# A change to a kernel

A Trainium2 kernel in raw Bass. Each change is traced through the code before it is run; then its result is given, and at the end why.

## The inputs

From the reference program:

~~~python
kernel_name = 'mk_adaln_d2_jaxref_r4_4a64d1'
~~~

The reference program's inputs, by name, type and shape:

~~~text
L0_attn_x: float32 [4, 2048, 256]
L0_attn_W_qk: float32 [512, 256]
L0_attn_b_qk: float32 [512]
L0_attn_lepe_w: float32 [256, 1, 3]
L0_attn_lepe_b: float32 [256]
L0_ffn_Win: float32 [256, 64]
L0_ffn_bin_: float32 [64]
L0_ffn_W1: float32 [64, 16]
L0_ffn_b1: float32 [64, 16]
L0_ffn_W2: float32 [64, 16]
L0_ffn_b2: float32 [64]
L0_ffn_Wout: float32 [64, 256]
L0_ffn_bout: float32 [256]
L0_c: float32 [4, 256]
L0_wmod: float32 [256, 1536]
L1_attn_Wq: float32 [256, 256]
L1_attn_Wk: float32 [256, 256]
L1_attn_Wv: float32 [256, 256]
L1_attn_Wp: float32 [256, 256]
L1_attn_bp: float32 [256]
L1_ffn_w_gate: float32 [704, 256]
L1_ffn_w_up: float32 [704, 256]
L1_ffn_w_down: float32 [256, 704]
L1_c: float32 [4, 256]
L1_wmod: float32 [256, 1536]
~~~

## The kernel

This version passes the check below. Parts that the changes do not touch are left out, as marked.

~~~python
from contextlib import ExitStack, contextmanager
import numpy as np
import concourse.bass as bass
from concourse import mybir
F32 = mybir.dt.float32
BF16 = mybir.dt.bfloat16
ALU = mybir.AluOpType
ACT = mybir.ActivationFunctionType
AX_X = mybir.AxisListType.X
P = 128
B, N, D = 4, 2048, 256
C = D // P
TB = N // P
T = B * TB
GT = 4
GN = GT * P
# ... lines 17 to 21 left out
FI = 704
FC = -(-FI // P)
QB = 16
LN_EPS = 1e-5
MAGIC = 4194304.0
SUB_ONE = 1.0 + 2.0 ** -21
SA, CA, GA, SB_, CB, GB_ = range(6)
class Tiles:
    def __init__(self, sem):
        self.sem = sem
    def start(self, eng):
        eng.sem_inc(self.sem, 2)
    def done(self, ins):
        ins.then_inc(self.sem, 1)
    def ready(self, eng, g):
        eng.wait_ge(self.sem, g + 3)
    def before(self, eng, g, n):
        eng.wait_ge(self.sem, g + 3 - n)
class Held:
    def __init__(self, eng, sem):
        self.eng, self.sem = eng, sem
    def __call__(self):
        self.eng.sem_inc(self.sem, 1)
class Order:
    def __init__(self, eng, sem):
        self.eng, self.sem, self.base, self.n = eng, sem, 0, 0
    def __call__(self, ins):
        ins.then_inc(self.sem, 1)
        self.n += 1
        self.eng.wait_ge(self.sem, self.base + self.n)
    @contextmanager
    def loop(self, count, steps):
        base, n = self.base, self.n
        with self.eng.Fori(0, count) as i:
            self.base, self.n = base + (i * steps + n), 0
            yield i
            assert self.n == steps, (self.n, steps)
        self.base, self.n = base, n + count * steps
def pipelined(order, count, stages, unroll=2):
    lags = [lag for lag, _ in stages]
    head = unroll * (-(-(max(lags) + 1) // unroll))
    steps = [0] * len(stages)
    def step(s, python_s):
        for k, (lag, f) in enumerate(stages):
            if python_s is None or lag <= python_s < count + lag:
                before = order.n
                f(s - lag, (step.parity - lag) % unroll)
                steps[k] = order.n - before
    for s in range(head):
        step.parity = s
        step(s, s)
    trips = (count - head) // unroll
    if trips > 0:
        with order.loop(trips, unroll * sum(steps)) as i:
            for u in range(unroll):
                step.parity = u
                step(i * unroll + (head + u), None)
# ... lines 79 to 84 stand in the diff
        f(k, 1)
class Core:
    def __init__(self, nc, ctx, dram):
        self.nc, self.ctx, self.dram = nc, ctx, dram
        self.x = self.sb("x", [P, T, D])
        self.mod = self.sb("mod", [P, B, 6, D])
        self.gateT = self.sb("gateT", [P, C, B])
        self.ident = self.sb("ident", [P, P])
        self.ones3 = self.sb("ones3", [3, GN], BF16)
        self.part = self.sb("part", [3, 2])
# ... lines 95 to 100 stand in the diff
    def sem(self, name):
        return self.ctx.enter_context(self.nc.semaphore(name))
    def tiles(self, name):
        return Tiles(self.sem(name))
def split3(order, core, src, out, hi, rest):
    dve = order.eng
    order(dve.tensor_copy(hi, src))
    order(dve.scalar_tensor_tensor(rest, hi, core.part[:, 0:1], src, ALU.mult, ALU.add))
# ... lines 109 to 115 stand in the diff
            ins = dve.bn_stats(st[:, b * TB + t, :], core.x[:, b * TB + t, :])
            ins.then_inc(order.sem, 1)
            order.n += 1
    dve.wait_ge(order.sem, order.base + order.n)
    order(dve.tensor_tensor(core.mean[:, :], st[:, :, 1], st[:, :, 4], ALU.add))
    order(dve.tensor_tensor(core.rstd[:, :], st[:, :, 1], st[:, :, 4], ALU.subtract))
    order(dve.tensor_scalar(core.mean[:, :], core.mean[:, :], 0.5, None, ALU.mult))
    order(dve.tensor_tensor(core.rstd[:, :], core.rstd[:, :], core.rstd[:, :], ALU.mult))
    order(dve.tensor_tensor(st[:, :, 0], st[:, :, 2], st[:, :, 5], ALU.add))
    order(dve.tensor_scalar(core.rstd[:, :], core.rstd[:, :], 0.25, LN_EPS, ALU.mult, ALU.add))
    dve.scalar_tensor_tensor(st[:, :, 1], st[:, :, 0], 1.0 / D, core.rstd[:, :], ALU.mult, ALU.add
# ... lines 127 to 132 stand in the diff
def modulation(core, layer, cT, wmod):
    nc, L = core.nc, f"m{layer}_"
    with ExitStack() as ctx:
        c_sb = core.sb(L + "c", [P, C, B], ctx=ctx)
        s_sb = core.sb(L + "s", [P, C, B], ctx=ctx)
        c_all = core.sb(L + "c_all", [P, C, B, P], ctx=ctx)
        ones = core.sb(L + "ones", [P, P], ctx=ctx)
        w_sb = core.sb(L + "w", [P, C, 6 * D], ctx=ctx)
        sign = core.sb(L + "sign", [P, B, 2, D], ctx=ctx)
        sT = core.sb(L + "sT", [P, C, B], ctx=ctx)
        loaded, silu, spread, rows, copied, o_sem = (
            core.sem(L + n) for n in ("loaded", "silu", "spread", "rows", "copied", "order"))
        CW = 3 * D // 2
        block = ctx.enter_context(nc.Block())
        @block.sync
        def _(sp):
            sp.dma_start(c_sb[:, :, :], cT.rearrange("(k p) b -> p k b", p=P)).then_inc(loaded, 16)
            sp.dma_start(w_sb[:, :, :], wmod.rearrange("(k p) n -> p k n", p=P)).then_inc(loaded, 16)
            if layer == 0:
                sp.dma_start(core.ident[:, :], core.dram["ident"]).then_inc(loaded, 16)
                sp.dma_start(core.part[:, :], core.dram["part"]).then_inc(loaded, 16)
                for b in range(B):
                    sp.dma_start(core.x[:, b * TB:(b + 1) * TB, :], core.dram["L0_attn_x"][b].rearrange(
                        "(t p) d -> p t d", p=P)).then_inc(loaded, 16)
        @block.scalar
        def _(act):
            act.wait_ge(loaded, 128 if layer == 0 else 32)
            act.activation(s_sb[:, :, :], c_sb[:, :, :], ACT.Silu).then_inc(silu, 1)
        @block.tensor
        def _(pe):
# ... lines 163 to 181 left out
        def _(dve):
            order = Order(dve, o_sem)
# ... lines 184 to 186 left out
            dve.wait_ge(silu, 1)
# ... lines 188 to 213 left out
def modulated(order, core, b, t, scale, out, done):
    dve = order.eng
    g = b * TB + t
    order(dve.tensor_scalar(out, core.x[:, g, :], core.mean[:, bass.ds(g, 1)], core.rstd[:, bass.ds(g, 1)],
                            ALU.subtract, ALU.mult))
    done(dve.tensor_tensor(out, out, core.mod[:, b, scale, :], ALU.mult))
def attention0(core):
    nc, d = core.nc, core.dram
    with ExitStack() as ctx:
        sb = lambda name, shape, dt=F32: core.sb("a0_" + name, shape, dt, ctx)
        sem = lambda name: core.sem("a0_" + name)
        tiles = lambda name: core.tiles("a0_" + name)
# ... lines 226 to 235 left out
        norm = sb("norm", [P, 2, D])
        h = sb("h", [P, 2, C, P + 1])
        hT = sb("hT", [P, 2, C, P])
# ... lines 239 to 251 left out
        loaded, var_ready, std_ready, o_sem, o_act, bias_ready, sums_ready, rot1_done, rot1_copied, rot2_done, mix_ready, taps_ready = (
            sem(n) for n in ("loaded", "var_ready", "std_ready", "order", "act_order", "bias_ready", "sums_ready",
                             "rot1_done", "rot1_copied", "rot2_done", "mix_ready", "taps_ready"))
        h_scaled, h_ready, h_turned, hT_ready, hTb_ready, k_summed, k_exp, k_ready, kv_added = (
            tiles(n) for n in ("h_scaled", "h_ready", "h_turned", "hT_ready", "hTb_ready", "k_summed", "k_exp", "k_ready",
                               "kv_added"))
        q_summed, q_exp, q_ready, pe_ready, out_summed, x_ready = (
            tiles(n) for n in ("q_summed", "q_exp", "q_ready", "pe_ready", "out_summed", "x_ready"))
        ps = core.ps
# ... lines 261 to 269 left out
        def _(sp):
            sp.dma_start(w[:, :, :], d["W_qkT"].rearrange("(k p) n -> p k n", p=P)).then_inc(loaded, 16)
            sp.dma_start(rot[:, :, :, :], d["rot"]).then_inc(loaded, 16)
            sp.dma_start(block_mask[:, :], d["block_mask"]).then_inc(loaded, 16)
            sp.dma_start(head_mask[:, :], d["head_mask"]).then_inc(loaded, 16)
            for c in range(C):
                rows = slice(c * P, (c + 1) * P)
                sp.dma_start(lepe[:, c, 0:3], d["L0_attn_lepe_w"][rows].rearrange("p o n -> p (o n)")).then_inc(loaded, 16)
                sp.dma_start(lepe[:, c, 3:4], d["L0_attn_lepe_b"][rows].rearrange("(p a) -> p a", a=1)).then_inc(loaded, 16)
            sp.dma_start(b_row[:, :], d["L0_attn_b_qk"].rearrange("(a n) -> a n", a=1).broadcast_to([3, 2 * D])
                         ).then_inc(loaded, 16)
        @block.vector
        def _(dve):
            order = Order(dve, o_sem)
# ... lines 284 to 288 left out
            dve.wait_ge(loaded, 16 * LOADS)
# ... lines 290 to 294 left out
            def batch(b):
# ... lines 296 to 331 left out
                def residual(q, p):
                    for j in range(GT):
                        g, s = b * TB + q * GT + j, j % 2
                        out_summed.ready(dve, g)
                        order(dve.tensor_scalar(z[:, s, :, :], out_ps[s][:, :, P:P + HC], 1e-6, None, ALU.add))
                        order(dve.reciprocal(z[:, s, :, :], z[:, s, :, :]))
                        order(dve.tensor_tensor(
                            att[:, s, :].rearrange("p (c h e) -> p c h e", c=C, h=HC),
                            out_ps[s][:, :, 0:P].rearrange("p c (h e) -> p c h e", h=HC),
                            z[:, s, :, :].unsqueeze(3).to_broadcast([P, C, HC, HD]), ALU.mult))
                        order(dve.tensor_tensor(att[:, s, :], pe_ps[s], att[:, s, :], ALU.add))
                        x_ready.done(dve.tensor_tensor(core.x[:, g, :], core.x[:, g, :], att[:, s, :], ALU.add))
# ... lines 344 to 349 left out
        def _(pool):
            held = Held(pool, core.sem("a0_pool_turns"))
            for s in (h_ready, hTb_ready):
                s.start(pool)
            def batch(b):
                def shifted(t, p):
                    g = b * TB + t
                    h_scaled.ready(pool, g)
                    kv_added.before(pool, g, 2)
                    held()
                    h_ready.done(pool.tensor_tensor(h[:, p, :, 0:P], norm[:, p, :].rearrange("p (c n) -> p c n", c=C),
                                                    core.mod[:, b, SA, :].rearrange("p (c n) -> p c n", c=C), ALU.add))
                def kept(t, p):
                    g = b * TB + t
                    hT_ready.ready(pool, g)
                    held()
                    hTb_ready.done(pool.tensor_copy(hTb[:, :, bass.ds(t * P + 1, P)], hT[:, p, :, :]))
                pool.wait_ge(x_ready.sem, b * TB + 2)
                held()
                pipelined(Order(pool, None), TB, [(0, shifted), (1, kept)])
# ... lines 370 to 372 left out
        def _(act):
# ... lines 374 to 377 left out
            def batch(b):
# ... lines 379 to 406 left out
        def _(pe):
            for s in (h_turned, k_summed, kv_added, q_summed, out_summed):
                s.start(pe)
            pe.wait_ge(loaded, 16 * LOADS)
            pe.wait_ge(bias_ready, 1)
            def batch(b):
# ... lines 413 to 432 left out
                pe.wait_ge(x_ready.sem, b * TB + 2)
# ... lines 434 to 465 left out
def feedforward0(core):
    nc, d = core.nc, core.dram
    with ExitStack() as ctx:
        sb = lambda name, shape, dt=F32: core.sb("f0_" + name, shape, dt, ctx)
        sem = lambda name: core.sem("f0_" + name)
        tiles = lambda name: core.tiles("f0_" + name)
# ... lines 472 to 475 left out
        w_gated = sb("w_gated", [P, B, D])
# ... lines 477 to 479 left out
        norm = sb("norm", [P, 2, D])
        h = sb("h", [P, 2, GT, D])
        hT = sb("hT", [P, 2, C, GN])
        relu = sb("relu", [P, HALF, GN])
        gT = sb("gT", [P, 2, GN])
        loaded, var_ready, std_ready, o_sem, ready = (sem(n) for n in ("loaded", "var_ready", "std_ready", "order", "ready"))
        h_scaled, h_ready, h_turned, hT_ready, s_summed, relu_ready, g_ready, out_summed, x_ready = (
            tiles(n) for n in ("h_scaled", "h_ready", "h_turned", "hT_ready", "s_summed", "relu_ready", "g_ready",
                               "out_summed", "x_ready"))
        ps = core.ps
# ... lines 490 to 492 left out
        def _(sp):
            for half in range(2):
                rows, cols = slice(half * M0, (half + 1) * M0), slice(half * HALF, (half + 1) * HALF)
                sp.dma_start(w_in[:, :, rows], d["L0_ffn_Win"].rearrange("(k p) n -> p k n", p=P)).then_inc(loaded, 16)
                for dst, name in ((w1, "L0_ffn_W1"), (b1, "L0_ffn_b1"), (w2, "L0_ffn_W2")):
                    sp.dma_start(dst[rows, :], d[name][:, cols]).then_inc(loaded, 16)
                sp.dma_start(w_out[rows, :], d["L0_ffn_Wout"]).then_inc(loaded, 16)
            sp.wait_ge(ready, 1)
            sp.dma_start(b2[0:M0, :], d["L0_ffn_b2"].rearrange("(p a) -> p a", a=1)).then_inc(loaded, 16)
            for half in range(2):
                sp.dma_start(bin_row[:, half * M0:(half + 1) * M0],
                             d["L0_ffn_bin_"].rearrange("(a n) -> a n", a=1).broadcast_to([3, M0])).then_inc(loaded, 16)
            sp.dma_start(bo_row[:, :], d["L0_ffn_bout"].rearrange("(a n) -> a n", a=1).broadcast_to([3, D])).then_inc(loaded, 16)
        @block.vector
        def _(dve):
            order = Order(dve, o_sem)
# ... lines 509 to 511 left out
            dve.wait_ge(loaded, 16 * (LOADS + 2))
# ... lines 513 to 519 left out
            def batch(b):
# ... lines 521 to 537 left out
                def residual(q, p):
                    for j in range(GT):
                        g = b * TB + q * GT + j
                        out_summed.ready(dve, g)
                        x_ready.done(dve.tensor_tensor(core.x[:, g, :], ps[:, 4 + j % 2, 0:D], core.x[:, g, :], ALU.add))
# ... lines 543 to 546 left out
        def _(pool):
            held = Held(pool, core.sem("f0_pool_turns"))
            h_ready.start(pool)
            def batch(b):
                def shifted(q, p):
                    for j in range(GT):
                        g = b * TB + q * GT + j
                        h_scaled.ready(pool, g)
                        if j == 0:
                            h_turned.before(pool, b * GB + q, 2)
                        held()
                        h_ready.done(pool.tensor_tensor(h[:, p, j, :], norm[:, j % 2, :], core.mod[:, b, SB_, :], ALU.add))
                pipelined(Order(pool, None), GB, [(0, shifted)])
# ... lines 560 to 562 left out
        def _(act):
# ... lines 564 to 566 left out
            def batch(b):
                def turned(q, p):
                    G = b * GB + q
                    h_turned.ready(act, G)
                    s_summed.before(act, G, 2)
                    hT_ready.done(act.activation(hT[:, p, :, :], ps[:, 0:C, :], ACT.Copy))
                def expand(q, p):
                    G = b * GB + q
                    s_summed.ready(act, G)
                    for j in range(HALF):
                        if j == 0:
                            g_ready.before(act, G, 1)
                        relu_ready.done(act.activation(relu[:, j, :], ps[:, 2 + p, :], ACT.Relu,
                                                       bias=b1[:, j:j + 1], scale=w1[:, j:j + 1]))
                pipelined(Order(act, None), GB, [(0, turned), (1, expand)])
# ... lines 582 to 585 left out
        def _(pe):
# ... lines 587 to 589 left out
            def batch(b):
# ... lines 591 to 613 left out
                pe.wait_ge(x_ready.sem, b * TB + 2)
# ... lines 615 to 617 left out
def attention1(core):
# ... lines 619 to 665 left out
    with ExitStack() as ctx:
        sb = lambda name, shape, dt=F32: core.sb("a1_" + name, shape, dt, ctx)
        sem = lambda name: core.sem("a1_" + name)
        tiles = lambda name: core.tiles("a1_" + name)
# ... lines 670 to 672 left out
        w_gated = sb("w_gated", [P, C, D])
        bp_row, bp3 = sb("bp_row", [3, D]), sb("bp3", [3, B, D], BF16)
        norm = sb("norm", [P, 2, D])
# ... lines 676 to 687 left out
        with ExitStack() as early:
            eb = lambda name, shape, dt=F32: core.sb("a1_" + name, shape, dt, early)
            hT = eb("hT", [P, C, GN])
# ... lines 691 to 696 left out
        loaded, var_ready, std_ready, o_sem, ready, stored, gated = (
            sem(n) for n in ("loaded", "var_ready", "std_ready", "order", "ready", "stored", "gated"))
        h_scaled, h_ready, h_turned, hT_ready, qk_summed, part_hi, part_rest, part_mid, part_lo = (
            tiles(n) for n in ("h_scaled", "h_ready", "h_turned", "hT_ready", "qk_summed", "part_hi", "part_rest",
                               "part_mid", "part_lo"))
# ... lines 702 to 705 left out
        stacked, top_in = sem("stacked"), sem("top_in")
        oT_summed, oT_ready, out_summed, x_ready = (tiles(n) for n in ("oT_summed", "oT_ready", "out_summed", "x_ready"))
        ps = core.ps
# ... lines 709 to 712 left out
        def _(sp):
            for i, name in enumerate(("WqT", "WkT")):
                sp.dma_start(w_qk[:, :, i * D:(i + 1) * D], d[name].rearrange("(k p) n -> p k n", p=P)).then_inc(loaded, 16)
            sp.dma_start(w_v[:, :, :], d["WvT"].rearrange("(k p) n -> p k n", p=P)).then_inc(loaded, 16)
            sp.dma_start(w_p[:, :, :], d["WpT"].rearrange("(k p) n -> p k n", p=P)).then_inc(loaded, 16)
            sp.dma_start(bp_row[:, :], d["L1_attn_bp"].rearrange("(a n) -> a n", a=1).broadcast_to([3, D])).then_inc(loaded, 16)
            sp.wait_ge(ready, 1)
            held = Held(sp, core.sem("a1_queue_turns"))
            with sp.Fori(0, B) as b:
                for G in range(GB):
                    for i in range(2 * C):
# ... lines 724 to 726 left out
                        if n >= 1:
                            sp.wait_ge(stored, b * (16 * GB * 2 * C) + 16 * n)
                        held()
                        sp.dma_start(scratch[i // C, i % C, :, :, G * GN:(G + 1) * GN], parts[:, n % 2, :, :]).then_inc(stored, 16)
                sp.wait_ge(stored, b * (16 * GB * 2 * C) + 16 * GB * 2 * C)
# ... lines 732 to 763 left out
        def _(dve):
            order = Order(dve, o_sem)
# ... lines 766 to 770 left out
            dve.wait_ge(loaded, 16 * (LOADS - 1))
# ... lines 772 to 776 left out
            def batch(b):
                for c in range(C):
                    ins = dve.tensor_tensor(w_gated[:, c, :], w_p[:, c, :], core.mod[:, b, GA, :], ALU.mult)
                    order(ins) if c < C - 1 else ins.then_inc(gated, 1)
# ... lines 781 to 793 left out
                def step(kind, hd, r, index, s, slot):
# ... lines 795 to 825 left out
                def residual(t, p):
                    g = b * TB + t
                    out_summed.ready(dve, g)
                    x_ready.done(dve.tensor_tensor(core.x[:, g, :], ps[:, 2 + p, 0:D], core.x[:, g, :], ALU.add))
# ... lines 830 to 833 left out
        def _(pool):
            held = Held(pool, core.sem("a1_pool_turns"))
            for s in (h_ready, vh_ready):
                s.start(pool)
            def batch(b):
                def shifted(q, p):
                    for j in range(GT):
                        g = b * TB + q * GT + j
                        h_scaled.ready(pool, g)
                        h_turned.before(pool, g, 2)
                        held()
                        h_ready.done(pool.tensor_tensor(h[:, j % 2, :], norm[:, j % 2, :], core.mod[:, b, SA, :], ALU.add))
                def head_v(hd, p):
                    n = b * H + hd
                    if not (isinstance(hd, int) and hd < 2):
                        pv_summed.ready(pool, (n - 1) * TB - 1)
                    held()
                    vh_ready.done(pool.tensor_copy(vh[:, p, :, 0:HD], v_all[:, :, bass.ds(hd * HD, HD)]))
                pipelined(Order(pool, None), GB, [(0, shifted)])
                v_kept.ready(pool, b * TB + TB - 1)
                held()
                pipelined(Order(pool, None), H, [(0, head_v)])
# ... lines 856 to 860 left out
        def _(act):
# ... lines 862 to 864 left out
            def batch(b):
                vh_ready.ready(act, b * H - 1)
                def groups(q, p):
# ... lines 868 to 871 left out
                    for i in range(2 * C):
                        n = G * 2 * C + i
                        qk_summed.ready(act, n)
                        act.wait_ge(stored, (n - 1) * 16) if not (isinstance(q, int) and q == 0 and i < 2) else None
# ... lines 876 to 908 left out
        def _(pe):
            for s in (h_turned, qk_summed, v_summed, step_filled, scores, pv_summed, oT_summed, out_summed):
                s.start(pe)
            pe.wait_ge(loaded, 16 * (LOADS - 1))
            pe.wait_ge(ready, 1)
            def batch(b):
# ... lines 915 to 939 left out
                pe.wait_ge(x_ready.sem, b * TB + 2)
# ... lines 941 to 943 left out
                def step(kind, hd, r, index, s, slot):
# ... lines 945 to 988 left out
                def head(hd, r, first, plan):
                    s = 0
                    for t, now in enumerate(plan):
                        for q in range(GB):
# ... lines 993 to 998 left out
                            elif q < len(now) + (q > 1):
                                kind, offset, index = now[q - (q > 1)]
                                step(kind, hd + offset, r + offset, index, first + s, slot_of(r, s))
                                s += 1
                heads(Order(pe, None), 0, head)
                step("out", H - 1, H - 1, 0, H * STEPS - 1, 1)
                step_read.ready(pe, (b + 1) * (H * STEPS) - 1)
                pe.wait_ge(gated, b + 1)
                def turn(t, p):
                    oT_ready.before(pe, b * TB + t, 2)
                    for c in range(C):
                        ins = pe.transpose(ps[:, p, c * P:(c + 1) * P], o_tok[:, t, c * P:(c + 1) * P], core.ident[:, :])
                    oT_summed.done(ins)
                def outs(t, p):
                    g = b * TB + t
                    oT_ready.ready(pe, g)
                    x_ready.before(pe, g, 2)
                    for c in range(C):
                        pe.matmul(ps[:, 2 + p, 0:D], oT[:, p, c, :], w_gated[:, c, :], start=(c == 0), stop=False)
                    out_summed.done(pe.matmul(ps[:, 2 + p, 0:D], core.ones3[:, 0:P], bp3[:, b, :], start=False, stop=True))
                for t in range(TB):
                    turn(t, t % 2)
                    if t >= 1:
                        outs(t - 1, (t - 1) % 2)
                outs(TB - 1, (TB - 1) % 2)
            with pe.Fori(0, B) as b:
                batch(b)
def fp4_scale(order, x, amax, scale, inv):
    dve = order.eng
    order(dve.tensor_reduce(amax, x.rearrange("p (a e) -> p a e", e=QB), AX_X, ALU.max, apply_absolute_value=True))
    order(dve.tensor_scalar(scale, amax, 1.0 / 6.0, 1e-12, ALU.mult, ALU.max))
    order(dve.reciprocal(inv, scale))
# ... lines 1031 to 1041 stand in the diff
    nc, d = core.nc, core.dram
    with ExitStack() as ctx:
        sb = lambda name, shape, dt=F32: core.sb("f1_" + name, shape, dt, ctx)
# ... lines 1045 to 1080 stand in the diff
        def _(sp):
            for i, (name, r, m, n) in enumerate(W):
                if i:
                    sp.wait_ge(w_normed, i)
                sp.dma_start(w_raw[0:m, 0:n], d[name][r:r + m, :]).then_inc(loaded, 16)
            held = Held(sp, core.sem("f1_queue_turns"))
            with sp.Fori(0, B) as b:
                with sp.Fori(0, TB) as t:
                    x_ready.ready(sp, b * TB + t)
                    held()
                    sp.dma_start(out[b, bass.ds(t * P, P), :], core.x[:, b * TB + t, :]).then_inc(stored, 16)
# ... lines 1092 to 1099 stand in the diff
            for i, (name, r, m, n) in enumerate(W):
                act.wait_ge(w_normed, i + 1)
                act.activation(w_abs[0:m, 0:n], w_t[0:m, 0:n], ACT.Abs, scale=MAGIC).then_inc(w_abs_ready, 1)
                for k in range(0, n, P):
                    act.wait_ge(w_turned, turned + 1)
                    kk = min(P, n - k)
                    if n == D:
                        at = r + (FI if name == "L1_ffn_w_up" else 0)
                        dst = w_gu[:, k // P, at:at + m]
                    else:
# ... lines 1110 to 1153 stand in the diff
                    dve.wait_ge(w_turned, turned)
                fp4_round(order, w_t[0:m, 0:n], w_abs[0:m, 0:n], ht[0:m, 0, 0:n], hq[0:m, 0, 0:n], sc,
                          lambda ins: ins.then_inc(w_quant, 1))
# ... lines 1157 to 1207 stand in the diff
                s.start(pe)
            turned = 0
            for i, (name, r, m, n) in enumerate(W):
                pe.wait_ge(w_quant, i + 1)
                for k in range(0, n, P):
                    kk = min(P, n - k)
                    if turned >= 2:
                        pe.wait_ge(w_kept, turned - 1)
# ... lines 1216 to 1253 stand in the diff
    cos, sin = np.cos(theta), np.sin(theta)
    rot = np.zeros((P, C, 2, P), np.float32)
    for i in range(half):
        c, r = 2 * i // P, 2 * i % P
        m = np.array([[cos[i], -sin[i]], [sin[i], cos[i]]], np.float32)
        rot[r:r + 2, c, 0, r:r + 2] = m
        rot[r:r + 2, c, 1, r:r + 2] = m.T
    block_mask = np.kron(np.eye(HC), np.ones((HD, HD))).astype(np.float32) / N
    head_mask = np.kron(np.eye(HC), np.ones((HD, 1))).astype(np.float32) / N
    part = np.array([[0, 0], [-1, 0], [-1, -1]], np.float32)
    return {"ident": np.eye(P, dtype=np.float32), "rot": rot, "block_mask": block_mask, "head_mask": head_mask, "part": part}
def program(nc, d, out, last=4):
    with ExitStack() as ctx:
        core = Core(nc, ctx, d)
        modulation(core, 0, d["L0_cT"], d["L0_wmod"])
# ... lines 1269 to 1297 left out
~~~

## The check

Each version is built for the chip and then run in the instruction-level simulator with its race detector on. The run must end, and the outputs must be finite and agree with the reference within bounds. A version can fail by a data race, a semaphore race, a deadlock, NaN or inf, wrong values, a read of memory that it has not written, or a refusal by the build. The simulator fills memory that was never written with NaN and refuses most reads of bytes that still belong to an earlier tile.

## Change 1, to the kernel above

~~~diff
--- before.py
+++ after.py
@@ -79,6 +79,27 @@
     for s in range(head + max(trips, 0) * unroll, count + max(lags)):
         step.parity = s
         step(s, s)
+def stream(order, per, stages):
+    counts = [0] * len(stages)
+    def step(b, s):
+        for k, (lag, f) in enumerate(stages):
+            t, at = s - lag, b
+            if t < 0:
+                if isinstance(b, int) and b == 0:
+                    continue
+                t, at = t + per, b - 1
+            if isinstance(at, int) and at == B:
+                continue
+            before = order.n
+            f(at, t)
+            counts[k] = order.n - before
+    for s in range(per):
+        step(0, s)
+    with order.loop(B - 1, per * sum(counts)) as i:
+        for s in range(per):
+            step(i + 1, s)
+    for s in range(max(lag for lag, _ in stages)):
+        step(B, s)
 def pairs(order, count, steps, f):
     with order.loop(count // 2, steps) as k:
         f(k, 0)
@@ -95,6 +116,7 @@
         self.bns = self.sb("bns", [P, T, 6])
         self.mean = self.sb("mean", [P, T])
         self.rstd = self.sb("rstd", [P, T])
+        self.shift = self.sb("shift", [P, T])
         self.ps = ctx.enter_context(nc.psum_tensor("ps", [P, 8, 512], F32))
     def sb(self, name, shape, dt=F32, ctx=None):
         return (ctx or self.ctx).enter_context(self.nc.sbuf_tensor(name, shape, dt))
@@ -109,7 +131,7 @@
     order(dve.tensor_copy(hi, rest))
     order(dve.scalar_tensor_tensor(rest, hi, core.part[:, 1:2], rest, ALU.mult, ALU.add))
     order(dve.tensor_copy(out, rest))
-def norm_stats(order, core, var_ready, std_ready):
+def norm_stats(order, core, var_ready, std_ready, stats_ready=None):
     dve, st = order.eng, core.bns
     with order.loop(B, TB) as b:
         for t in range(TB):
@@ -127,6 +149,8 @@
                              ).then_inc(var_ready, 1)
     dve.wait_ge(std_ready, 1)
     order(dve.reciprocal(core.rstd[:, :], st[:, :, 2]))
+    ins = dve.scalar_tensor_tensor(core.shift[:, :], core.mean[:, :], -1.0, core.rstd[:, :], ALU.mult, ALU.mult)
+    order(ins) if stats_ready is None else ins.then_inc(stats_ready, 1)
 def norm_sqrt(act, core, var_ready, std_ready):
     act.wait_ge(var_ready, 1)
     act.activation(core.bns[:, :, 2], core.bns[:, :, 1], ACT.Sqrt).then_inc(std_ready, 1)
@@ -1031,11 +1055,14 @@
     order(dve.tensor_scalar(inv, inv, 1.0 - 2.0 ** -23, None, ALU.mult))
 def fp4_round(order, xn, xa, t, out, scale, done):
     dve = order.eng
-    m, n = out.shape
-    order(dve.scalar_tensor_tensor(t, xa, SUB_ONE * MAGIC, xn, ALU.max, ALU.add))
-    order(dve.scalar_tensor_tensor(t, xa, SUB_ONE * MAGIC, t, ALU.max, ALU.subtract))
-    done(dve.scalar_tensor_tensor(blocks(out), blocks(t), -1.0, scale.unsqueeze(2).to_broadcast([m, n // QB, QB]),
-                                  ALU.mult, ALU.mult))
+    m, n = t.shape
+    order(dve.scalar_tensor_tensor(t, xa, SUB_ONE * MAGIC, xn, ALU.max, ALU.subtract))
+    ins = dve.scalar_tensor_tensor(t, xa, SUB_ONE * MAGIC, t, ALU.max, ALU.subtract)
+    if scale is None:
+        done(ins)
+        return
+    order(ins)
+    done(dve.tensor_tensor(blocks(out), blocks(t), scale.unsqueeze(2).to_broadcast([m, n // QB, QB]), ALU.mult))
 def blocks(ap):
     return ap.rearrange("p (a e) -> p a e", e=QB)
 def feedforward1(core, out):
@@ -1045,36 +1072,40 @@
         sem = lambda name: core.sem("f1_" + name)
         tiles = lambda name: core.tiles("f1_" + name)
         GU = 2 * FI
-        w_raw = sb("w_raw", [P, FI])
-        w_abs = sb("w_abs", [P, FI])
-        w_t = sb("w_t", [P, FI])
         w_gu = sb("w_gu", [P, C, GU])
         w_down = sb("w_down", [P, FC, D])
-        w_gated = sb("w_gated", [P, FC, D])
+        w_gated = sb("w_gated", [P, B, FC, D])
         norm = sb("norm", [P, 2, D])
         h = sb("h", [P, 2, D])
+        ht = sb("ht", [P, 2, FI])
+        hq = sb("hq", [P, 2, FI])
+        xT = sb("xT", [P, 2, C, P])
+        hT = sb("hT", [P, 2, FC, P])
+        amax, scale, inv = sb("amax", [P, FI // QB]), sb("scale", [P, 2, FI // QB]), sb("inv", [P, FI // QB])
+        xq, xn, xa, xt = sb("xq", [P, 2, D]), sb("xn", [P, 2, D]), sb("xa", [P, 2, D]), sb("xt", [P, D])
+        xamax, xscale, xinv = sb("xamax", [P, D // QB]), sb("xscale", [P, 2, D // QB]), sb("xinv", [P, D // QB])
+        with ExitStack() as early:
+            w_raw, w_abs, w_t = (core.sb("f1_" + n, [P, FI], F32, early) for n in ("w_raw", "w_abs", "w_t"))
         hn = sb("hn", [P, 2, FI])
         ha = sb("ha", [P, 2, FI])
-        ht = sb("ht", [P, 2, FI])
-        hq = sb("hq", [P, 2, FC * P])
-        xT = sb("xT", [P, 2, C, P])
         silu = sb("silu", [P, 2, FI])
-        act_h = sb("act_h", [P, 2, FI])
-        hT = sb("hT", [P, 2, FC, P])
-        amax, scale, inv = sb("amax", [P, 2, FI // QB]), sb("scale", [P, 2, FI // QB]), sb("inv", [P, 2, FI // QB])
-        xq, xn, xa, xt = sb("xq", [P, 2, D]), sb("xn", [P, 2, D]), sb("xa", [P, 2, D]), sb("xt", [P, 2, D])
-        xamax, xscale, xinv = sb("xamax", [P, 2, D // QB]), sb("xscale", [P, 2, D // QB]), sb("xinv", [P, 2, D // QB])
-        loaded, var_ready, std_ready, o_sem, o_act, w_normed, w_abs_ready, w_quant, w_turned, w_kept, gated, stored = (
-            sem(n) for n in ("loaded", "var_ready", "std_ready", "order", "act_order", "w_normed", "w_abs_ready", "w_quant", "w_turned", "w_kept",
-                             "gated", "stored"))
-        h_scaled, h_ready, x_normed, x_abs, x_quant, x_turned, xT_ready, gu_summed, silu_ready, h_normed, h_abs, h_quant, h_turned, hT_ready, out_summed, x_ready = (
-            tiles(n) for n in ("h_scaled", "h_ready", "x_normed", "x_abs", "x_quant", "x_turned", "xT_ready", "gu_summed",
-                               "silu_ready", "h_normed", "h_abs", "h_quant", "h_turned", "hT_ready", "out_summed", "x_ready"))
+        act_h = sb("act_h", [P, FI])
+        loaded, var_ready, std_ready, stats_ready, o_sem, w_normed, w_abs_ready, w_quant, w_turned, w_kept, gated, stored = (
+            sem(n) for n in ("loaded", "var_ready", "std_ready", "stats_ready", "order", "w_normed", "w_abs_ready", "w_quant",
+                             "w_turned", "w_kept", "gated", "stored"))
+        hT_begun, modulated_x = sem("hT_begun"), sem("modulated_x")
+        x_norm, h_ready, x_normed, x_abs, x_quant, x_turned, xT_ready, gu_summed, silu_ready = (
+            tiles(n) for n in ("x_norm", "h_ready", "x_normed", "x_abs", "x_quant", "x_turned", "xT_ready", "gu_summed",
+                               "silu_ready"))
+        h_normed, h_abs, h_rounded, h_quant, h_turned, hT_ready, out_summed, x_ready = (
+            tiles(n) for n in ("h_normed", "h_abs", "h_rounded", "h_quant", "h_turned", "hT_ready", "out_summed", "x_ready"))
         ps = core.ps
         flat = lambda a, n: ps[:, a:a + 3, :].rearrange("p a n -> p (a n)")[:, 0:n]
         gu_ps = [flat(0, GU), flat(3, GU)]
+        LAST = FI - (FC - 1) * P
         W = [(name, r, min(P, FI - r), D) for name in ("L1_ffn_w_gate", "L1_ffn_w_up") for r in range(0, FI, P)]
         W += [("L1_ffn_w_down", r, P, FI) for r in range(0, D, P)]
+        W_TURNS = sum(-(-n // P) for *_, n in W)
         by_block = lambda ap: ap.unsqueeze(2).to_broadcast([ap.shape[0], ap.shape[1], QB])
         block = ctx.enter_context(nc.Block())
         @block.sync
@@ -1092,8 +1123,7 @@
             sp.wait_ge(stored, 16 * T)
         @block.scalar
         def _(act):
-            order = Order(act, o_act)
-            for s in (x_abs, xT_ready, silu_ready, h_abs, hT_ready):
+            for s in (x_norm, x_abs, xT_ready, silu_ready, h_abs, hT_ready):
                 s.start(act)
             norm_sqrt(act, core, var_ready, std_ready)
             turned = 0
@@ -1110,44 +1140,55 @@
                         dst = w_down[0:kk, k // P, r:r + m]
                     act.activation(dst, ps[0:kk, turned % 2, 0:m], ACT.Copy).then_inc(w_kept, 1)
                     turned += 1
-            def batch(b):
-                def x_side(t, p):
-                    g = b * TB + t
-                    x_normed.ready(act, g)
-                    x_abs.done(act.activation(xa[:, p, :], xn[:, p, :], ACT.Abs, scale=MAGIC))
-                    x_turned.ready(act, g)
-                    gu_summed.before(act, g, 2)
-                    xT_ready.done(act.activation(xT[:, p, :, :], ps[:, 6, 0:D].rearrange("p (c n) -> p c n", c=C), ACT.Copy))
-                def h_side(t, p):
-                    g = b * TB + t
-                    gu_summed.ready(act, g)
-                    h_normed.before(act, g, 2)
-                    silu_ready.done(act.activation(silu[:, p, :], gu_ps[p][:, 0:FI], ACT.Silu))
-                    h_normed.ready(act, g)
-                    h_abs.done(act.activation(ha[:, p, :], hn[:, p, :], ACT.Abs, scale=MAGIC))
-                def h_turn(t, p):
-                    g = b * TB + t
-                    h_turned.ready(act, g)
-                    out_summed.before(act, g, 2)
-                    order(act.activation(hT[:, p, 0:4, :], ps[:, 6, :].rearrange("p (c n) -> p c n", c=4), ACT.Copy))
-                    order(act.activation(hT[:, p, 4, :], ps[:, 7, 0:P], ACT.Copy))
-                    hT_ready.done(act.activation(hT[0:FI - 5 * P, p, 5, :], ps[0:FI - 5 * P, 7, P:2 * P], ACT.Copy))
-                pipelined(order, TB, [(0, x_side), (1, h_side), (1, h_turn)])
-            with order.loop(B, 2 * TB) as b:
-                batch(b)
+            def x_normal(b, t):
+                g = b * TB + t
+                h_ready.before(act, g, 2)
+                x_norm.done(act.activation(norm[:, t % 2, :], core.x[:, g, :], ACT.Identity,
+                                           bias=core.shift[:, bass.ds(g, 1)], scale=core.rstd[:, bass.ds(g, 1)]))
+            def x_absolute(b, t):
+                g = b * TB + t
+                x_normed.ready(act, g)
+                x_quant.before(act, g, 2)
+                x_abs.done(act.activation(xa[:, t % 2, :], xn[:, t % 2, :], ACT.Abs, scale=MAGIC))
+            def x_turn(b, t):
+                g = b * TB + t
+                x_turned.ready(act, g)
+                gu_summed.before(act, g, 2)
+                xT_ready.done(act.activation(xT[:, t % 2, :, :], ps[:, 3 * (t % 2), 0:D].rearrange("p (c n) -> p c n", c=C),
+                                             ACT.Copy))
+            def gate(b, t):
+                g = b * TB + t
+                gu_summed.ready(act, g)
+                h_normed.before(act, g, 2)
+                silu_ready.done(act.activation(silu[:, t % 2, :], gu_ps[t % 2][:, 0:FI], ACT.Silu))
+            def h_absolute(b, t):
+                g = b * TB + t
+                h_normed.ready(act, g)
+                h_rounded.before(act, g, 2)
+                h_abs.done(act.activation(ha[:, t % 2, :], hn[:, t % 2, :], ACT.Abs, scale=MAGIC))
+            def h_turn(b, t):
+                g = b * TB + t
+                h_turned.ready(act, g)
+                out_summed.before(act, g, 2)
+                act.activation(hT[:, t % 2, 0:4, :], ps[:, 6, :].rearrange("p (c n) -> p c n", c=4), ACT.Copy
+                               ).then_inc(hT_begun, 1)
+                act.activation(hT[:, t % 2, 4, :], ps[:, 7, 0:P], ACT.Copy).then_inc(hT_begun, 1)
+                hT_ready.done(act.activation(hT[0:LAST, t % 2, 5, :], ps[0:LAST, 7, P:2 * P], ACT.Copy))
+            act.wait_ge(stats_ready, 1)
+            stream(Order(act, None), TB, [(2, x_turn), (4, h_turn), (0, x_normal), (3, h_absolute), (1, x_absolute), (2, gate)])
         @block.vector
         def _(dve):
             order = Order(dve, o_sem)
-            for s in (h_scaled, x_normed, x_quant, h_normed, h_quant, x_ready):
+            for s in (x_normed, x_quant, h_normed, h_rounded, x_ready):
                 s.start(dve)
-            norm_stats(order, core, var_ready, std_ready)
+            norm_stats(order, core, var_ready, std_ready, stats_ready)
             turned = 0
             for i, (name, r, m, n) in enumerate(W):
                 dve.wait_ge(loaded, 16 * (i + 1))
                 sc = scale[0:m, 0, 0:n // QB]
-                fp4_scale(order, w_raw[0:m, 0:n], amax[0:m, 0, 0:n // QB], sc, inv[0:m, 0, 0:n // QB])
+                fp4_scale(order, w_raw[0:m, 0:n], amax[0:m, 0:n // QB], sc, inv[0:m, 0:n // QB])
                 dve.wait_ge(w_normed, i)
-                dve.tensor_tensor(blocks(w_t[0:m, 0:n]), blocks(w_raw[0:m, 0:n]), by_block(inv[0:m, 0, 0:n // QB]), ALU.mult
+                dve.tensor_tensor(blocks(w_t[0:m, 0:n]), blocks(w_raw[0:m, 0:n]), by_block(inv[0:m, 0:n // QB]), ALU.mult
                                   ).then_inc(w_normed, 1)
                 dve.wait_ge(w_abs_ready, i + 1)
                 if i:
@@ -1157,51 +1198,64 @@
                 turned += -(-n // P)
             dve.wait_ge(w_kept, turned)
             dve.wait_ge(w_quant, len(W))
-            def batch(b):
-                for c in range(FC):
-                    k = min(P, FI - c * P)
-                    ins = dve.tensor_tensor(w_gated[0:k, c, :], w_down[0:k, c, :], core.mod[0:k, b, GB_, :], ALU.mult)
-                    order(ins) if c < FC - 1 else ins.then_inc(gated, 1)
-                def x_side(t, p):
-                    g = b * TB + t
-                    h_ready.before(dve, g, 2)
-                    modulated(order, core, b, t, CB, norm[:, p, :], h_scaled.done)
-                    h_ready.ready(dve, g)
-                    fp4_scale(order, h[:, p, :], xamax[:, p, :], xscale[:, p, :], xinv[:, p, :])
-                    x_normed.done(dve.tensor_tensor(blocks(xn[:, p, :]), blocks(h[:, p, :]), by_block(xinv[:, p, :]), ALU.mult))
-                    x_abs.ready(dve, g)
-                    x_turned.before(dve, g, 2)
-                    fp4_round(order, xn[:, p, :], xa[:, p, :], xt[:, p, :], xq[:, p, :], xscale[:, p, :], x_quant.done)
-                def residual(t, p):
-                    g = b * TB + t
-                    out_summed.ready(dve, g)
-                    x_ready.done(dve.tensor_tensor(core.x[:, g, :], ps[:, 7, D:2 * D], core.x[:, g, :], ALU.add))
-                def h_side(t, p):
-                    g = b * TB + t
-                    silu_ready.ready(dve, g)
-                    order(dve.tensor_tensor(act_h[:, p, :], gu_ps[p][:, FI:GU], silu[:, p, :], ALU.mult))
-                    fp4_scale(order, act_h[:, p, :], amax[:, p, :], scale[:, p, :], inv[:, p, :])
-                    h_normed.done(dve.tensor_tensor(blocks(hn[:, p, :]), blocks(act_h[:, p, :]), by_block(inv[:, p, :]), ALU.mult))
-                    h_abs.ready(dve, g)
-                    h_turned.before(dve, g, 2)
-                    fp4_round(order, hn[:, p, :], ha[:, p, :], ht[:, p, :], hq[:, p, 0:FI], scale[:, p, :], h_quant.done)
-                pipelined(order, TB, [(0, x_side), (2, residual), (1, h_side)])
-            with order.loop(B, 5 + TB * 14) as b:
-                batch(b)
+            def x_scale(b, t):
+                g, p = b * TB + t, t % 2
+                h_ready.ready(dve, g)
+                fp4_scale(order, h[:, p, :], xamax[:, :], xscale[:, p, :], xinv[:, :])
+                x_normed.done(dve.tensor_tensor(blocks(xn[:, p, :]), blocks(h[:, p, :]), by_block(xinv[:, :]), ALU.mult))
+            def x_round(b, t):
+                g, p = b * TB + t, t % 2
+                x_abs.ready(dve, g)
+                x_turned.before(dve, g, 2)
+                x_quant.ready(dve, g - 1)
+                fp4_round(order, xn[:, p, :], xa[:, p, :], xt[:, :], xq[:, p, :], xscale[:, p, :], x_quant.done)
+            def h_scale(b, t):
+                g, p = b * TB + t, t % 2
+                silu_ready.ready(dve, g)
+                h_normed.ready(dve, g - 1)
+                order(dve.tensor_tensor(act_h[:, :], gu_ps[p][:, FI:GU], silu[:, p, :], ALU.mult))
+                h_quant.before(dve, g, 2)
+                fp4_scale(order, act_h[:, :], amax[:, :], scale[:, p, :], inv[:, :])
+                h_normed.done(dve.tensor_tensor(blocks(hn[:, p, :]), blocks(act_h[:, :]), by_block(inv[:, :]), ALU.mult))
+            def h_round(b, t):
+                g, p = b * TB + t, t % 2
+                h_abs.ready(dve, g)
+                h_quant.before(dve, g, 2)
+                fp4_round(order, hn[:, p, :], ha[:, p, :], ht[:, p, :], None, None, h_rounded.done)
+            def residual(b, t):
+                g = b * TB + t
+                out_summed.ready(dve, g)
+                x_ready.done(dve.tensor_tensor(core.x[:, g, :], ps[:, 7, D:2 * D], core.x[:, g, :], ALU.add))
+            stream(order, TB, [(5, residual), (2, x_round), (4, h_round), (3, h_scale), (1, x_scale)])
         @block.gpsimd
         def _(pool):
             held = Held(pool, core.sem("f1_pool_turns"))
-            h_ready.start(pool)
-            def batch(b):
-                def shifted(t, p):
-                    g = b * TB + t
-                    h_scaled.ready(pool, g)
-                    x_normed.before(pool, g, 2)
-                    held()
-                    h_ready.done(pool.tensor_tensor(h[:, p, :], norm[:, p, :], core.mod[:, b, SB_, :], ALU.add))
-                pipelined(Order(pool, None), TB, [(0, shifted)])
-            with pool.Fori(0, B) as b:
-                batch(b)
+            for s in (h_ready, h_quant):
+                s.start(pool)
+            def x_modulate(b, t):
+                g, p = b * TB + t, t % 2
+                x_norm.ready(pool, g)
+                x_normed.before(pool, g, 2)
+                held()
+                pool.tensor_tensor(h[:, p, :], norm[:, p, :], core.mod[:, b, CB, :], ALU.mult).then_inc(modulated_x, 1)
+                pool.wait_ge(modulated_x, g + 1)
+                held()
+                h_ready.done(pool.tensor_tensor(h[:, p, :], h[:, p, :], core.mod[:, b, SB_, :], ALU.add))
+            def h_rescale(b, t):
+                g, p = b * TB + t, t % 2
+                h_rounded.ready(pool, g)
+                h_turned.before(pool, g, 2)
+                held()
+                h_quant.done(pool.tensor_tensor(blocks(hq[:, p, :]), blocks(ht[:, p, :]), by_block(scale[:, p, :]), ALU.mult))
+            def gate_weights():
+                pool.wait_ge(w_kept, W_TURNS)
+                for b in range(B):
+                    pool.tensor_tensor(w_gated[:, b, 0:FC - 1, :], w_down[:, 0:FC - 1, :],
+                                       core.mod[:, b, GB_, :].unsqueeze(1).to_broadcast([P, FC - 1, D]), ALU.mult).then_inc(gated, 1)
+                    pool.tensor_tensor(w_gated[0:LAST, b, FC - 1, :], w_down[0:LAST, FC - 1, :],
+                                       core.mod[0:LAST, b, GB_, :], ALU.mult).then_inc(gated, 1)
+            gate_weights()
+            stream(Order(pool, None), TB, [(0, x_modulate), (4, h_rescale)])
         @block.tensor
         def _(pe):
             for s in (x_turned, gu_summed, h_turned, out_summed):
@@ -1216,38 +1270,42 @@
                     pe.transpose(ps[0:kk, turned % 2, 0:m], hq[0:m, 0, k:k + kk], core.ident[0:m, 0:m]).then_inc(w_turned, 1)
                     turned += 1
             pe.wait_ge(w_kept, turned)
-            def batch(b):
-                def gate_up(t, p):
-                    g = b * TB + t
-                    x_quant.ready(pe, g)
-                    xT_ready.before(pe, g, 1)
+            def turn_x(b, t):
+                g, p = b * TB + t, t % 2
+                x_quant.ready(pe, g)
+                h_normed.before(pe, g, 2)
+                for c in range(C):
+                    ins = pe.transpose(ps[:, 3 * p, c * P:(c + 1) * P], xq[:, p, c * P:(c + 1) * P], core.ident[:, :])
+                x_turned.done(ins)
+            def gate_up(third):
+                def f(b, t):
+                    g, p = b * TB + t, t % 2
+                    if third == 0:
+                        xT_ready.ready(pe, g)
+                    a, e = third * GN, min((third + 1) * GN, GU)
                     for c in range(C):
-                        ins = pe.transpose(ps[:, 6, c * P:(c + 1) * P], xq[:, p, c * P:(c + 1) * P], core.ident[:, :])
-                    x_turned.done(ins)
-                    xT_ready.ready(pe, g)
-                    h_normed.before(pe, g, 2)
-                    for a in range(0, GU, 512):
-                        e = min(a + 512, GU)
-                        for c in range(C):
-                            ins = pe.matmul(gu_ps[p][:, a:e], xT[:, p, c, :], w_gu[:, c, a:e], start=(c == 0), stop=(c == C - 1))
-                    gu_summed.done(ins)
-                def down(t, p):
-                    g = b * TB + t
-                    h_quant.ready(pe, g)
-                    x_ready.before(pe, g, 1)
-                    for c in range(FC):
-                        k = min(P, FI - c * P)
-                        ins = pe.transpose(ps[0:k, 6 + c // 4, (c % 4) * P:(c % 4 + 1) * P], hq[:, p, c * P:c * P + k], core.ident[:, :])
-                    h_turned.done(ins)
-                    hT_ready.ready(pe, g)
-                    for c in range(FC):
-                        k = min(P, FI - c * P)
-                        ins = pe.matmul(ps[:, 7, D:2 * D], hT[0:k, p, c, :], w_gated[0:k, c, :], start=(c == 0), stop=(c == FC - 1))
-                    out_summed.done(ins)
-                pe.wait_ge(gated, b + 1)
-                pipelined(Order(pe, None), TB, [(0, gate_up), (1, down)])
-            with pe.Fori(0, B) as b:
-                batch(b)
+                        ins = pe.matmul(gu_ps[p][:, a:e], xT[:, p, c, :], w_gu[:, c, a:e], start=(c == 0), stop=(c == C - 1))
+                    if third == 2:
+                        gu_summed.done(ins)
+                return f
+            def turn_h(b, t):
+                g, p = b * TB + t, t % 2
+                h_quant.ready(pe, g)
+                x_ready.before(pe, g, 1)
+                for c in range(FC):
+                    k = min(P, FI - c * P)
+                    ins = pe.transpose(ps[0:k, 6 + c // 4, (c % 4) * P:(c % 4 + 1) * P], hq[:, p, c * P:c * P + k], core.ident[:, :])
+                h_turned.done(ins)
+            def down(b, t):
+                g, p = b * TB + t, t % 2
+                hT_ready.ready(pe, g)
+                pe.wait_ge(hT_begun, 2 * (g + 1))
+                for c in range(FC):
+                    k = min(P, FI - c * P)
+                    ins = pe.matmul(ps[:, 7, D:2 * D], hT[0:k, p, c, :], w_gated[0:k, b, c, :], start=(c == 0), stop=(c == FC - 1))
+                out_summed.done(ins)
+            pe.wait_ge(gated, 2 * B)
+            stream(Order(pe, None), TB, [(2, turn_x), (2, gate_up(0)), (4, turn_h), (2, gate_up(1)), (4, down), (2, gate_up(2))])
 def constants():
     half = D // 2
     theta = (1.0 / 10000.0 ** (np.arange(half, dtype=np.float32) / np.float32(half))).astype(np.float32)
~~~

### Trace

1. Hunks, in order.
 - `stream(order, per, stages)`: a new scheduler over all B*TB tiles, with a Python prologue, a hardware loop of B-1 trips and an epilogue.
 - `core.shift` [128, 64], written at the end of `norm_stats`, with an optional `stats_ready`.
 - `fp4_round`: sign handling altered, and a form with no scale.
 - f1 buffers: `w_gated` becomes [P, B, FC, D]; `w_raw, w_abs, w_t` move into an early stack, and `hn`, `ha`, `silu` follow it; several buffers become single.
 - New semaphores `hT_begun`, `modulated_x`, `x_norm`, `h_rounded`, `stats_ready`; `W_TURNS` and `LAST` are new.
 - ACT takes normalisation; Pool takes modulate, rescale and weight gating; DVE and PE are re-cut into stages. The x transposes move from bank 6 to bank 0 or 3.

2. `stream` indices. For s in 0..15 at b=0 a stage of lag L is skipped while s<L, then called with t=s-L. In the loop b=i+1; a negative t becomes t+16 with at=b-1. In the epilogue, t>=0 gives at=B=4, which `if isinstance(at, int) and at == B` skips, so DVE's lag 5 drains tiles 11..15 of the last batch. Counts are all set by s=5, so the assertion `self.n == steps` holds. TB is 16, so parity t%2 equals g%2. The indexing is sound.

3. `fp4_round` arithmetic. Formerly t = K+xn, then K-t = -rounded, then times -1. Now `ALU.max, ALU.subtract` gives K-xn, then K-(K-xn) = +rounded. The multiply by scale needs no sign. The weight call still passes `sc`, so its `w_quant` increment lands on the last multiply. Closed.

4. `shift`. `order(dve.reciprocal(core.rstd...))` waits before `core.shift = mean * -1 * rstd`. ACT computes func(scale*in+bias), so rstd*x - mean*rstd is (x-mean)*rstd. ACT executes `act.wait_ge(stats_ready, 1)` before the first `x_normal`. The other callers take `order(ins)`, which only adds one to a running count. Closed.

5. Space. Core: x 65536, mod 24576, ident 512, ones3 1024, bns 1536, mean, rstd and shift 768, small items 40; about 93992 bytes. f1 after the early stack closes: w_gu 11264, w_down 6144, w_gated 24576, norm and h 4096, ht and hq 11264, xT 2048, hT 6144, amax/scale/inv 704, xq/xn/xa 6144, xt 1024, x scales 256, hn/ha/silu 16896, act_h 2816; 93376. Total 187368, below the roughly 208 KiB usable that the Trainium skill gives under its SBUF size table. It fits.

6. Reused bytes. Does `hn` overwrite weight scratch still being read? DVE writes `hn` after `dve.wait_ge(w_kept, turned)` and `dve.wait_ge(w_quant, len(W))`. ACT writes `ha` only after `h_normed.ready`, later than those waits. `silu` follows `gu_summed`. Ordered.

7. Weight gating. `W_TURNS` = 12*2 + 2*6 = 36, equal to ACT's final `turned`. `LAST` = 704-640 = 64, matching the rows written in chunk 5. Pool operands are SBUF only. PE waits for `gated` at 2*B = 8, all increments from Pool. Closed.

8. PSUM. `turn_x(g)` writes bank 3*(g%2) after `h_normed.before(pe, g, 2)`; that increment follows DVE's read of the up half and, through `silu_ready`, ACT's read of the gate half. `gate_up(0)` waits `xT_ready`. `turn_h(g)` waits `x_ready` of g-1 before touching bank 7, and `down` waits `hT_ready` and `hT_begun` at 2*(g+1) before writing it. No two engines meet on a bank.

9. Single buffers. `act_h` is guarded by `h_normed.ready(dve, g - 1)`, `xt` by `x_quant.ready(dve, g - 1)`. `ht` and `scale` are held by `h_quant.before(dve, g, 2)`. Pool's second operation waits `modulated_x` at g+1, so it follows the first one's write of `h`. Closed.

10. Do the four queues' stage orders admit a schedule? ACT: `[(2, x_turn), (4, h_turn), (0, x_normal), (3, h_absolute), (1, x_absolute), (2, gate)]`. Pool: `[(0, x_modulate), (4, h_rescale)]`. Each engine issues its own list in order, and a wait blocks what follows it in that engine's stream.
 Steps 0 to 3: at step 0 ACT runs `x_normal(0)` and Pool `x_modulate(0)`. At step 1 ACT does `x_normal(1)`, then `x_absolute(0)` after DVE's `x_scale(0)`. At step 2 DVE `x_round(0)`, PE `turn_x(0)`, ACT `x_turn(0)`, then PE's three thirds and ACT `gate(0)`. At step 3 DVE `h_scale(0)`, ACT `h_absolute(0)`. Pool has finished `x_modulate(3)` by then. All progress.

11. Step 4 (b=0). ACT: `x_turn(2)`, then `h_turn(0)`, then `x_normal(4)`. `x_turn(2)` completes: DVE's `x_round(2)` needs `x_abs` of 2 from ACT step 3, and PE's `turn_x(2)` follows it.
 ACT `h_turn(0)`: `h_turned.ready(act, 0)` waits for 3. Only 2 has come from `s.start(pe)`; the third comes from PE `turn_h(0)`.
 PE `turn_h(0)`: `h_quant.ready(pe, 0)` waits for 3. Only 2 from `s.start(pool)`; the third comes from Pool `h_rescale(0)`.
 Pool at step 4 runs `x_modulate(4)` before `h_rescale(0)`. `x_norm.ready(pool, 4)` waits for 7. `x_norm` stands at 2 plus four tiles (0..3) = 6; the seventh comes from ACT `x_normal(4)`, behind `h_turn(0)`.

12. Could anything break the cycle? `x_norm` is incremented only in `x_normal`, `h_quant` only in `h_rescale`, `h_turned` only in `turn_h`. ACT is strict FIFO per the Trainium skill's TensorE page, and Pool's `wait_ge` stands ahead of its rescale. DVE does supply `h_rounded(0)` at its step 4, but Pool never reaches the wait for it. So ACT waits for PE, PE for Pool and Pool for ACT, with no timing dependence.

13. Remaining places. DVE's residual at lag 5 precedes PE's need for it; `x_scale(s-1)` needs only Pool's step s-1; `gate(s-2)` needs PE's step s, whose `down` needs an earlier ACT stage of that step. Only the Pool order closes a loop. No race or illegal operand was found in what runs before step 4.

14. Forecast: the weight phase and steps 0 to 3 of the stream should run cleanly, then ACT, PE and Pool stop for ever at step 4 of the first batch. The deadlock is certain on every schedule, and no earlier fault was found to precede it.

Verdict before the run: it deadlocks (chance of passing: 3 in 100).

### Result

The version deadlocked.

~~~text
DeadlockException: Deadlock detected!
simulate(): machine quiescent with 6 timeline(s) still parked — deadlock:
  Core 0: PE waits for PL, PL waits for ACT, ACT waits for PE.
  The program has branches, so an instruction said to be still to come may never run.
  Core 0: PE is stuck at I-18866 (EventSemaphore, just before kernel.py:1297): f1_h_quant (Sem216) is 2 and must be >= 3. PL I-18355 (TensorTensor, kernel.py:1249) would add 1, but comes 5 instructions after I-18347, where PL is stuck; 31 more instructions would add to it.
  Core 0: PL is stuck at I-18347 (EventSemaphore, just before kernel.py:1240): f1_x_norm (Sem204) is 6 and must be >= 7. ACT I-15168 (Activation, kernel.py:1146) would add 1, but comes 4 instructions after I-15163, where ACT is stuck; 27 more instructions would add to it.
  Core 0: ACT is stuck at I-15163 (EventSemaphore, just before kernel.py:1173): f1_h_turned (Sem217) is 2 and must be >= 3. PE I-18872 (Matmult, kernel.py:1297) would add 1, but comes 6 instructions after I-18866, where PE is stuck; 31 more instructions would add to it.
  Core 0: DVE is stuck at I-16609 (TensorTensor, kernel.py:1228): f1_out_summed (Sem219) is 2 and must be >= 3. PE I-18882 (Matmult, kernel.py:1305) would add 1, but comes 15 instructions after I-18866, where PE is stuck; 31 more instructions would add to it.
  Core 0: SP is stuck at I-14993 (EventSemaphore, just before kernel.py:1122): f1_x_ready (Sem220) is 2 and must be >= 3. DVE I-16609 (TensorTensor, kernel.py:1228) would add 1, but DVE is stuck at it; 31 more instructions would add to it.
~~~

## Trying a fix

Steps 10 to 12 found this fault: PE stuck on `f1_h_quant` 2 of 3, PL on `f1_x_norm` 6 of 7 and ACT on `f1_h_turned` 2 of 3 are its three waits. The repair must put `h_rescale` before `x_modulate` in Pool's list, leaving ACT's order alone.

~~~diff
--- before.py
+++ after.py
@@ -1256,5 +1256,5 @@
                                        core.mod[0:LAST, b, GB_, :], ALU.mult).then_inc(gated, 1)
             gate_weights()
-            stream(Order(pool, None), TB, [(0, x_modulate), (4, h_rescale)])
+            stream(Order(pool, None), TB, [(4, h_rescale), (0, x_modulate)])
         @block.tensor
         def _(pe):
~~~

At step s, `h_rescale(s-4)` needs DVE's `h_round(s-4)`, whose inputs come from step s-1 or earlier, so PE, then ACT's `h_turn`, then `x_normal(s)`, then Pool's `x_modulate(s)` can follow. Counts and buffers do not change. The remaining risk is a semaphore race in code never yet reached, where one engine's increments follow closely, or rounding differences from `shift` and the new sign form. Both look minor beside the closed cycle. Chance of passing: 84 in 100.

The patched version passed the check.

The run confirms that the patched order ends cleanly and agrees with the reference; the patched version was not run on a chip. The swap cures the fault and adds no wait. It gives up `x_modulate(s)` running ahead of `h_rescale(s-4)`. "The repair must put `h_rescale` before `x_modulate`" is too strong: by the code, `(0, x_normal)` ahead of `(4, h_turn)` in ACT's list would also open the cycle, which no run tested.

## Why change 1 failed

The rule, from code and message: a parked `wait_ge` holds back everything later in its engine's stream. Before the change Pool's only stage here was `shifted`, and DVE did the scaling on both sides, so no lagged Pool stage could stand behind a wait on ACT.

A chip would be expected to hang too, since no schedule satisfies these waits (not run).

The trace in hindsight. The forecast before the first run was right, and steps 10 to 12 decided it.

- Step 12 says "`x_norm` is incremented only in `x_normal`", and the like for `h_quant` and `h_turned`; each also gets 2 from `start`, as step 11 counted.
- Step 13 says "Only the Pool order closes a loop"; ACT's `h_turn` ahead of `x_normal` is equally needed for the cycle.
- Step 4's "The other callers" rests on left-out lines.

The byte total 187368 and the 36 turns recount correctly. The patched version keeps the new arithmetic, buffers and banks of steps 3 to 9, so in the simulator those doubts are settled; it shows nothing about the chip.

To carry over. When work is re-cut into lagged stages listed per engine, follow each step at which a stage first runs and check across all engines that no stage waits, through other engines, for a stage that its own engine issues later, in that step or in a later one.
